# A change to a kernel

A Trainium2 kernel in raw Bass. Each change is traced through the code before it is run; then its result is given, and at the end why.

## The inputs

The reference program's inputs, by name, type and shape:

~~~text
L0_attn_x: float32 [8, 512, 128]
L0_attn_Wq: float32 [128, 128]
L0_attn_bq: float32 [128]
L0_attn_Wk: float32 [128, 128]
L0_attn_bk: float32 [128]
L0_attn_Wv: float32 [128, 128]
L0_attn_bv: float32 [128]
L0_attn_Wo: float32 [128, 128]
L0_attn_bo: float32 [128]
L0_attn_Wpk: float32 [128, 128]
L0_attn_bpk: float32 [128]
L0_attn_Wpq: float32 [128, 128]
L0_attn_bpq: float32 [128]
L0_attn_rel_emb: float32 [128, 128]
L0_ffn_W_r: float32 [128, 128]
L0_ffn_W_k: float32 [128, 128]
L0_ffn_W_v: float32 [128, 128]
L0_ffn_mu_r: float32 [128]
L0_ffn_mu_k: float32 [128]
L1_attn_Wq: float32 [128, 128]
L1_attn_Wk: float32 [128, 128]
L1_attn_Wv: float32 [128, 128]
L1_attn_u: float32 [16, 8]
L1_attn_v: float32 [16, 8]
L1_attn_Wo: float32 [128, 128]
L1_attn_bo: float32 [128]
L1_ffn_w1_w: float32 [512, 128]
L1_ffn_w1_s: float32 [512]
L1_ffn_w2_w: float32 [512, 128]
L1_ffn_w2_s: float32 [512]
L1_ffn_h1_w: float32 [512, 512]
L1_ffn_h1_s: float32 [512]
L1_ffn_h2_w: float32 [512, 512]
L1_ffn_h2_s: float32 [512]
L1_ffn_w3_w: float32 [128, 512]
L1_ffn_w3_s: float32 [128]
~~~

## The kernel

This version passes the check below. Parts that the changes do not touch are left out, as marked.

~~~python
from contextlib import ExitStack
import concourse.bass as bass
from concourse import mybir
F32 = mybir.dt.float32
BF16 = mybir.dt.bfloat16
U32 = mybir.dt.uint32
ALU = mybir.AluOpType
ACT = mybir.ActivationFunctionType
AX = mybir.AxisListType
B, T, C = 8, 512, 128
H = 16
DH = C // H
NT = T // 128
NHEAD = B * H
SPAN = 64
REL = 2 * SPAN
HID = 512
KH = HID // 128
EPS = 1e-5
Q_PART = [0, 0, 0, 1, 1, 2]
K_PART = [0, 1, 2, 0, 1, 0]
NTERM = len(Q_PART)
SR = NTERM * DH
R0 = SR + 3
R1 = 2 * SR
KHI, KLO, QLO, QHI = range(4)
GROUP = 4
NG = NHEAD // GROUP
UNROLL = 8
SCORE_AHEAD = 6
CORR_AHEAD, KEY_AHEAD, LOAD_AHEAD = 4, 6, 7
PITCH_A = SPAN + T + SPAN
PITCH_B = 3 * REL
WIN = 2 * REL
VC = DH + 1
VW = 32
BASE = 32
SCALE = {0: (3 * DH) ** -0.5, 1: DH ** -0.5}
def build(nc, t):
    top = ExitStack()
    with top:
        sems, held = {}, ExitStack()
        def sem(name):
            if name not in sems:
                sems[name] = held.enter_context(nc.semaphore(name))
            return sems[name]
        def start_phase():
            with nc.Block() as block:
                @block.sync
                def _(sp):
                    for handle in sems.values():
                        sp.sem_inc(handle, BASE)
        def end_phase():
            with nc.Block() as block:
                @block.sync
                def _(sp):
                    for handle in sems.values():
                        sp.sem_clear(handle)
            held.close()
            sems.clear()
        bank = [top.enter_context(nc.psum_tensor(f"bank{i}", [128, 512], F32)) for i in range(8)]
        def dram(name, shape, dt):
            return nc.dram_tensor(name, shape, dt, kind="Internal").ap()
# ... lines 64 to 70 left out
        def tables_phase():
            with ExitStack() as ctx:
                def sb(name, shape, dt=F32):
                    return ctx.enter_context(nc.sbuf_tensor(name, shape, dt))
# ... lines 75 to 85 left out
                rest, krest = sb("rest", [C, 2, REL]), sb("krest", [H, REL + T])
                ones, zeros = sb("ones", [SR, T], BF16), sb("zeros", [128, T], BF16)
                zf = sb("zf", [128, 3 * REL])
                bias = sb("bias", [C, 4])
# ... lines 90 to 93 left out
                with nc.Block() as block:
                    @block.sync
                    def _(sp):
# ... lines 97 to 112 left out
                        for i in range(3):
                            sp.dma_start(table[:, SR + i, 0:REL], kparts[i][:, 0:REL]).then_inc(s_out, 16)
                            sp.dma_start(table[:, SR + i, REL:2 * REL], zeros[0:H, 0:REL]).then_inc(s_out, 16)
                        for b in range(B):
                            own = slice(b * H, b * H + H)
                            sp.dma_start(stack[0][own, SR:R0, KLO, :], ones[:, :]).then_inc(s_out, 16)
                            sp.dma_start(stack[0][own, SR:R0, KHI, :], ones[:, :]).then_inc(s_out, 16)
                            sp.dma_start(stack[0][own, SR:R0, QLO, :], zeros[0:SR, :]).then_inc(s_out, 16)
                            for i in range(3):
                                sp.dma_start(stack[0][own, SR + i, QHI, :], kparts[i][:, REL:REL + T]).then_inc(s_out, 16)
                        n_out = 4 * (2 + 2 * NT) + 2 * NTERM + 6 + 6 * B
                        sp.wait_ge(s_out, BASE + 16 * n_out)
                    @block.tensor
                    def _(pe):
                        pe.wait_ge(s_in, BASE + 16 * 8)
                        pe.matmul(bank[0][:, 0:REL], wpk[:, :], relt[:, :], start=True, stop=True).then_inc(s_ps, 1)
                        pe.matmul(bank[1][:, 0:REL], wpq[:, :], relt[:, :], start=True, stop=True).then_inc(s_ps, 1)
                        pe.wait_ge(s_e, BASE + 4)
                        pe.matmul(bank[2][0:H, 0:REL + 1], negblock[:, :], e[:, :], start=True, stop=True).then_inc(s_kps, 1)
                    @block.scalar
                    def _(act):
                        act.wait_ge(s_in, BASE + 16 * 8)
                        nc.scalar.activation(sc[:, 0:1], cols[:, 0:1], ACT.Identity, scale=SCALE[0]).then_inc(s_col, 1)
                        nc.scalar.activation(sc[:, 1:2], cols[:, 3:4], ACT.Identity, scale=SCALE[0]).then_inc(s_col, 1)
                        act.wait_ge(s_ps, BASE + 2)
                        nc.scalar.activation(pk[:, :], bank[0][:, 0:REL], ACT.Identity, bias=cols[:, 2:3]).then_inc(s_pk, 1)
                        act.wait_ge(s_col, BASE + 2)
                        nc.scalar.activation(pq[:, :], bank[1][:, 0:REL], ACT.Identity, bias=sc[:, 1:2], scale=SCALE[0]).then_inc(s_pk, 1)
                    @block.vector
                    def _(v):
# ... lines 143 to 146 left out
                        v.wait_ge(s_pk, BASE + 2)
                        v.tensor_tensor(bias[:, QLO:QLO + 1], sc[:, 0:1], pq[:, 0:1], ALU.add).then_inc(s_d, 1)
                        v.tensor_tensor(bias[:, QHI:QHI + 1], sc[:, 0:1], pq[:, last:REL], ALU.add).then_inc(s_d, 1)
                        v.tensor_tensor(bias[:, KLO:KLO + 1], cols[:, 1:2], pk[:, 0:1], ALU.add).then_inc(s_d, 1)
                        v.tensor_tensor(bias[:, KHI:KHI + 1], cols[:, 1:2], pk[:, last:REL], ALU.add).then_inc(s_d, 1)
                        v.tensor_scalar(d[:, 0, :], pq[:, :], pq[:, 0:1], None, ALU.subtract).then_inc(s_d, 1)
# ... lines 153 to 180 left out
                part = [sb(f"part{i}", [C, 4, T], BF16) for i in range(3)]
                left = sb("left", [C, 4, T])
                vt = sb("vt", [128, H, NT, VC])
                n_out = 2 * NTERM + 1
# ... lines 185 to 189 left out
                with nc.Block() as block:
                    @block.sync
                    def _(sp):
# ... lines 193 to 195 left out
                        with sp.Fori(0, B) as b:
# ... lines 197 to 204 left out
                            for j in range(NTERM):
                                rows = slice(DH * j, DH * j + DH)
                                sp.dma_start(stack[0][own, rows, KHI:KLO + 1, :], part[K_PART[j]][:, KHI:KLO + 1, :]).then_inc(p_out, 16)
                                sp.dma_start(stack[0][own, rows, QLO:QHI + 1, :], part[Q_PART[j]][:, QLO:QHI + 1, :]).then_inc(p_out, 16)
                            sp.wait_ge(p_v, BASE + b + 1)
                            sp.sem_inc(held_off, 1)
# ... lines 211 to 214 left out
                    def _(pe):
                        pe.wait_ge(w_in, BASE + 16 * 4)
                        with pe.Fori(0, B) as b:
                            pe.wait_ge(x_in, BASE + 16 * b + 16)
                            pe.wait_ge(p_full, BASE + b)
                            pe.wait_ge(p_v, BASE + b)
                            pe.matmul(bank[0][:, :], wq[:, :], xt[:, :], start=True, stop=True).then_inc(p_ps, 1)
                            pe.matmul(bank[1][:, :], wk[:, :], xt[:, :], start=True, stop=True).then_inc(p_ps, 1)
                            for n in range(NT):
                                last = pe.matmul(bank[2][:, n * 128:(n + 1) * 128], xt[:, n * 128:(n + 1) * 128], wv[:, :],
                                                 start=True, stop=True)
                            last.then_inc(v_ps, 1)
                    @block.scalar
                    def _(act):
                        with act.Fori(0, B) as b:
                            act.wait_ge(p_ps, BASE + 2 * b + 2)
                            act.wait_ge(p_lo, BASE + b)
                            for arr, src, scale in ((QLO, 0, SCALE[0]), (QHI, 0, SCALE[0]), (KLO, 1, 1.0), (KHI, 1, 1.0)):
                                last = nc.scalar.activation(full[:, arr, :], bank[src][:, :], ACT.Identity,
                                                            bias=bias[:, arr:arr + 1], scale=scale)
                            last.then_inc(p_full, 1)
                            act.wait_ge(p_full, BASE + b + 1)
                            act.wait_ge(p_out, BASE + 16 * n_out * b)
                            nc.scalar.copy(part[0][:, :, :], full[:, :, :]).then_inc(p_hi, 1)
                    @block.vector
                    def _(v):
# ... lines 241 to 243 left out
                        with v.Fori(0, B) as b:
# ... lines 245 to 251 left out
                            v.wait_ge(p_hi, BASE + b + 1)
                            v.tensor_tensor(left[:, :, :], full[:, :, :], part[0][:, :, :], ALU.subtract).then_inc(p_rest, 1)
                            v.wait_ge(p_rest, BASE + b + 1)
                            v.tensor_copy(part[1][:, :, :], left[:, :, :]).then_inc(p_mid, 1)
                            v.wait_ge(p_mid, BASE + b + 1)
                            v.tensor_tensor(part[2][:, :, :], left[:, :, :], part[1][:, :, :], ALU.subtract).then_inc(p_lo, 1)
        def attention_phase(layer):
            rel = layer == 0
            with ExitStack() as ctx:
                def sb(name, shape, dt=F32):
                    return ctx.enter_context(nc.sbuf_tensor(f"a{layer}_{name}", shape, dt))
                def s(name):
                    return sem(f"a{layer}_{name}")
                rows = R0 if rel else R1
                stk = [sb(f"stk{i}", [rows, 4, T], BF16) for i in range(UNROLL)]
                vs = sb("vs", [128, GROUP * NT * VC + VW - VC])
                prob = [sb(f"prob{i}", [128, NT, T]) for i in range(2)]
                probt = [sb(f"probt{i}", [128, NT, T]) for i in range(GROUP)]
                negmax = [sb(f"negmax{i}", [128, NT]) for i in range(2)]
                ident = sb("ident", [128, 128])
                mask = sb("mask", [128, 128], U32)
                outs = sb("outs", [128, T])
                if rel:
                    tab = [sb(f"tab{i}", [R0, 2 * REL], BF16) for i in range(UNROLL)]
                    keyside = [sb(f"keyside{i}", [128, T]) for i in range(2)]
                    sheared = [sb(f"sheared{i}", [128, T]) for i in range(4)]
                    corr = [sb(f"corr{i}", [128, NT, REL]) for i in range(2)]
                    band = [sb(f"band{i}", [128, NT, WIN]) for i in range(2)]
                score = bank[0:4]
                other, rbank, tbank, cbank = bank[4:8]
                s_const, s_pad, held_off = s("const"), s("pad"), s("held_off")
                stk_in = [s(f"stk_in{i}") for i in range(UNROLL)]
                v_in = s("v_in")
                score_mm, fixed, mid_fixed, added, maxed, exped = (s(n) for n in ("score_mm", "fixed", "mid_fixed", "added", "maxed", "exped"))
                turned, copied, pv_mm, out_copied, out_written = (s(n) for n in ("turned", "copied", "pv_mm", "out_copied", "out_written"))
                if rel:
                    key_mm, key_copied, a_written, corr_mm, corr_copied, b_written = (
                        s(n) for n in ("key_mm", "key_copied", "a_written", "corr_mm", "corr_copied", "b_written"))
                    sheared_in = [s(f"sheared_in{i}") for i in range(4)]
                    band_in = [s(f"band_in{i}") for i in range(2)]
                poskey_in = s("poskey_in")
                class Head:
                    def __init__(self, i, at):
                        self.i, self.slot = i + at // UNROLL, at % UNROLL
                        self.n = UNROLL * i + at
                    def use(self, ring):
                        return (UNROLL // ring) * self.i + self.slot // ring
                def cut(n):
                    return min(T, 128 * n + (REL + SPAN if rel else 128))
                def fix_cols(n):
                    a = 128 * n + (SPAN if rel else 0)
                    return a, min(T, a + 128)
                def mid_cols(n):
                    return 128 * n + 1, min(T, 128 * n + 129)
                def win_cols(n):
                    a, e = 128 * n - SPAN, 128 * n - SPAN + WIN
                    return max(a, 0), min(e, T), max(a, 0) - a
                def hold(q, event, value):
                    q.wait_ge(event, BASE + value)
                    q.sem_inc(held_off, 1)
                per_stk = 32
                def head_load(sp, h):
                    j = h.slot
                    if rel:
                        sp.dma_start(stk[j][:, :, :], stack[0][h.n]).then_inc(stk_in[j], 16)
                        sp.dma_start(tab[j][:, :], table[h.n % H]).then_inc(stk_in[j], 16)
                    else:
                        sp.dma_start(stk[j][0:SR, KLO:QHI + 1, :], stack[1][h.n, 0:SR]).then_inc(stk_in[j], 16)
                        sp.dma_start(stk[j][SR:R1, QLO:QHI + 1, :], stack[1][h.n, SR:R1, 1:3, :]).then_inc(stk_in[j], 16)
                def shear_a_write(sp, h):
                    hold(sp, key_copied, h.n + 1)
                    sp.dma_start(shear_a[h.slot % 4, :, SPAN:SPAN + T], keyside[h.slot % 2][:, :]).then_inc(a_written, 16)
                def shear_a_read(sp, h):
                    hold(sp, a_written, 16 * (h.n + 1))
                    skew = bass.AP(shear_a.tensor, (h.slot % 4) * 128 * PITCH_A, [[PITCH_A + 1, 128], [1, T]])
                    sp.dma_start(sheared[h.slot % 4][:, :], skew).then_inc(sheared_in[h.slot % 4], 16)
                def shear_b_write(sp, h):
                    hold(sp, corr_copied, h.n + 1)
                    dst = shear_b[h.slot % 4].rearrange("(n p) c -> p n c", p=128)[:, :, REL:2 * REL]
                    sp.dma_start(dst, corr[h.slot % 2][:, :, :]).then_inc(b_written, 16)
                def shear_b_read(sp, h):
                    hold(sp, b_written, 16 * (h.n + 1))
                    skew = bass.AP(shear_b.tensor, (h.slot % 4) * T * PITCH_B + REL,
                                   [[PITCH_B - 1, 128], [128 * PITCH_B, NT], [1, WIN]])
                    sp.dma_start(band[h.slot % 2][:, :, :], skew).then_inc(band_in[h.slot % 2], 16)
                def sync_step(sp, i, j, left):
                    n = UNROLL * i + j
                    if rel and left > CORR_AHEAD:
                        shear_a_write(sp, Head(i, j + CORR_AHEAD + 1))
                    if rel and left > 1:
                        hold(sp, added, 4 * (n + 1))
                        shear_b_read(sp, Head(i, j + 2))
                    if rel and left > 2:
                        shear_b_write(sp, Head(i, j + 3))
                    if left > LOAD_AHEAD - 1:
                        hold(sp, maxed, 4 * n)
                        head_load(sp, Head(i, j + LOAD_AHEAD))
                    if rel and left > CORR_AHEAD:
                        shear_a_read(sp, Head(i, j + CORR_AHEAD + 1))
                start_phase()
                with nc.Block() as block:
                    @block.sync
                    def _(sp):
                        if rel:
                            head_load(sp, Head(0, 0))
                        sp.dma_start(vs[:, 0:GROUP * NT * VC], values[0]).then_inc(v_in, 16)
                        sp.dma_start(ident[:, :], t["ident"]).then_inc(s_const, 16)
                        sp.dma_start(mask[:, :], t[f"mask{layer}"]).then_inc(s_const, 16)
                        if not rel:
                            for i in range(UNROLL):
                                for j in range(NTERM):
                                    sp.dma_start(stk[i][SR + DH * j:SR + DH * j + DH, KLO, :],
                                                 t["poskey"][K_PART[j]]).then_inc(poskey_in, 16)
                        for j in range(1 if rel else 0, LOAD_AHEAD):
                            head_load(sp, Head(0, j))
                        if rel:
                            for j in range(4):
                                shear_a_write(sp, Head(0, j))
                                shear_a_read(sp, Head(0, j))
                            shear_b_write(sp, Head(0, 0))
                            shear_a_write(sp, Head(0, 4))
                            shear_a_read(sp, Head(0, 4))
                            shear_b_read(sp, Head(0, 0))
                            shear_b_write(sp, Head(0, 1))
                            shear_b_read(sp, Head(0, 1))
                            shear_b_write(sp, Head(0, 2))
                        with sp.Fori(0, NHEAD // UNROLL - 1) as i:
                            for j in range(UNROLL):
                                sync_step(sp, i, j, NHEAD)
                        for j in range(UNROLL):
                            sync_step(sp, NHEAD // UNROLL - 1, j, UNROLL - 1 - j)
                        sp.wait_ge(out_written, BASE + 16 * NG)
                    def score_tile(pe, h, n):
                        tile, k = 4 * h.n + n, stk[h.slot]
                        q = slice(128 * n, 128 * n + 128)
                        c = cut(n)
                        if n == 0:
                            pe.wait_ge(stk_in[h.slot], BASE + per_stk * (h.i + 1))
                        pe.wait_ge(exped, BASE + tile - 3)
                        lo = SR if rel else R1
                        pe.matmul(score[n][:, 0:c], k[0:lo, QLO, q], k[0:lo, KLO, 0:c], start=True, stop=True)
                        khi = KHI if rel else KLO
                        if c < T:
                            pe.matmul(score[n][:, c:T], k[:, QHI, q], k[:, khi, c:T], start=True, stop=True)
                        pe.wait_ge(fixed, BASE + tile)
                        if not rel:
                            pe.wait_ge(mid_fixed, BASE + tile)
                        a, e = fix_cols(n)
                        last = pe.matmul(other[:, 0:e - a], k[:, QHI, q], k[:, khi, a:e], start=True, stop=True)
                        if not rel:
                            a, e = mid_cols(n)
                            last = pe.matmul(other[:, 128:128 + e - a], k[0:SR, QLO, q], k[0:SR, KLO, a:e],
                                             start=True, stop=True)
                        last.then_inc(score_mm, 1)
                    def turn(pe, h, k):
                        if k == 0:
                            pe.wait_ge(exped, BASE + 4 * h.n + 4)
                        pe.wait_ge(copied, BASE + 4 * h.n + k)
                        for n in range(NT):
                            last = pe.transpose(tbank[:, n * 128:(n + 1) * 128], prob[h.slot % 2][:, n, k * 128:(k + 1) * 128], ident[:, :])
                        last.then_inc(turned, 1)
                    def weigh(pe, h, k):
                        if k == 0:
                            pe.wait_ge(v_in, BASE + 16 * (h.use(GROUP) + 1))
                            pe.wait_ge(out_copied, BASE + h.use(GROUP))
                        pe.wait_ge(copied, BASE + 4 * h.n + k + 1)
                        for j in range(GROUP):
                            at = VC * (NT * j + k)
                            pe.matmul(cbank[32 * j:32 * j + VW, :], vs[:, at:at + VW], probt[j][:, k, :],
                                      start=(k == 0), stop=(k == NT - 1)).then_inc(pv_mm, 1)
                    def key_side(pe, h, corrs):
                        pe.wait_ge(stk_in[h.slot], BASE + per_stk * (h.i + 1))
                        pe.wait_ge(key_copied, BASE + h.n)
                        pe.wait_ge(corr_copied, BASE + corrs)
                        pe.matmul(rbank[:, :], tab[h.slot][:, 0:REL], stk[h.slot][:, KLO, :], start=True, stop=True).then_inc(key_mm, 1)
                    def correction(pe, h, keys):
                        pe.wait_ge(sheared_in[h.slot % 4], BASE + 16 * (h.use(4) + 1))
                        pe.wait_ge(key_copied, BASE + keys)
                        pe.wait_ge(corr_copied, BASE + h.n)
                        for n in range(NT):
                            q = slice(128 * n, 128 * n + 128)
                            pe.matmul(rbank[:, q], sheared[h.slot % 4][:, q], ident[:, :], start=True, stop=False)
                            last = pe.matmul(rbank[:, q], stk[h.slot][0:SR, QLO, q], tab[h.slot][0:SR, REL:2 * REL], start=False, stop=True)
                        last.then_inc(corr_mm, 1)
                    def ahead(i, j, k, tiles):
                        return Head(i, j + (k + tiles) // NT), (k + tiles) % NT
                    def tensor_step(pe, i, j, left):
                        own = Head(i, j)
                        for k in range(NT):
                            if left >= (k + SCORE_AHEAD) // NT:
                                score_tile(pe, *ahead(i, j, k, SCORE_AHEAD))
                            turn(pe, own, k)
                            if k and j % GROUP == GROUP - 1:
                                weigh(pe, own, k - 1)
                            if rel and k == 1 and left >= KEY_AHEAD:
                                key_side(pe, Head(i, j + KEY_AHEAD), own.n + CORR_AHEAD)
                        if rel and left >= CORR_AHEAD:
                            keys = own.n + KEY_AHEAD + 1 if left >= KEY_AHEAD else NHEAD
                            correction(pe, Head(i, j + CORR_AHEAD), keys)
                        if j % GROUP == GROUP - 1:
                            weigh(pe, own, NT - 1)
                    @block.tensor
                    def _(pe):
                        pe.wait_ge(s_const, BASE + 32)
                        if not rel:
                            pe.wait_ge(poskey_in, BASE + 16 * UNROLL * NTERM)
                        if rel:
                            for j in range(KEY_AHEAD):
                                key_side(pe, Head(0, j), 0)
                            for j in range(CORR_AHEAD):
                                correction(pe, Head(0, j), KEY_AHEAD)
                        for n in range(SCORE_AHEAD):
                            score_tile(pe, *ahead(0, 0, 0, n))
                        pe.wait_ge(s_pad, BASE + 1)
                        with pe.Fori(0, NHEAD // UNROLL - 1) as i:
                            for j in range(UNROLL):
                                tensor_step(pe, i, j, NHEAD)
                        for j in range(UNROLL):
                            tensor_step(pe, NHEAD // UNROLL - 1, j, UNROLL - 1 - j)
                    def fix(v, h, n):
                        tile = 4 * h.n + n
                        v.wait_ge(score_mm, BASE + tile + 1)
                        a, e = fix_cols(n)
                        v.sem_inc(held_off, 1)
                        v.copy_predicated(score[n][:, a:e], mask[:, 0:e - a], other[:, 0:e - a]).then_inc(fixed, 1)
                        v.wait_ge(fixed, BASE + tile + 1)
                        if rel:
                            if n == 0:
                                v.wait_ge(band_in[h.slot % 2], BASE + 16 * (h.use(2) + 1))
                            a, e, w = win_cols(n)
                            v.tensor_tensor(score[n][:, a:e], score[n][:, a:e], band[h.slot % 2][:, n, w:w + e - a], ALU.add).then_inc(added, 1)
                            v.wait_ge(added, BASE + tile + 1)
                        else:
                            a, e = mid_cols(n)
                            v.sem_inc(held_off, 1)
                            v.copy_predicated(score[n][:, a:e], ident[:, 0:e - a].bitcast(U32), other[:, 128:128 + e - a]).then_inc(mid_fixed, 1)
                            v.wait_ge(mid_fixed, BASE + tile + 1)
                        if n == 0:
                            v.wait_ge(exped, BASE + 4 * (h.n - 1))
                        v.tensor_reduce(negmax[h.slot % 2][:, n:n + 1], score[n][:, :], AX.X, ALU.max, negate=True).then_inc(maxed, 1)
                    def key_out(v, h):
                        v.wait_ge(key_mm, BASE + h.n + 1)
                        v.wait_ge(a_written, BASE + 16 * (h.n - 1))
                        v.tensor_copy(keyside[h.slot % 2][:, :], rbank[:, :]).then_inc(key_copied, 1)
                    @block.vector
                    def _(v):
                        v.memset(vs[:, GROUP * NT * VC:], 0.0).then_inc(s_pad, 1)
                        v.wait_ge(s_const, BASE + 32)
                        if rel:
                            for j in range(KEY_AHEAD):
                                key_out(v, Head(0, j))
                        for n in range(SCORE_AHEAD):
                            fix(v, *ahead(0, 0, 0, n))
                        def vector_step(i, j, left):
                            for k in range(NT):
                                if left >= (k + SCORE_AHEAD) // NT:
                                    fix(v, *ahead(i, j, k, SCORE_AHEAD))
                                if rel and k == 1 and left >= KEY_AHEAD:
                                    key_out(v, Head(i, j + KEY_AHEAD))
                        with v.Fori(0, NHEAD // UNROLL - 1) as i:
                            for j in range(UNROLL):
                                vector_step(i, j, NHEAD)
                        for j in range(UNROLL):
                            vector_step(NHEAD // UNROLL - 1, j, UNROLL - 1 - j)
                    def exp_tile(act, h, n):
                        act.wait_ge(maxed, BASE + 4 * h.n + n + 1)
                        if n == 0:
                            act.wait_ge(turned, BASE + 4 * (h.n - 1))
                        nc.scalar.activation(prob[h.slot % 2][:, n, :], score[n][:, :], ACT.Exp,
                                             bias=negmax[h.slot % 2][:, n:n + 1]).then_inc(exped, 1)
                    def copy_turned(act, h, k):
                        act.wait_ge(turned, BASE + 4 * h.n + k + 1)
                        act.wait_ge(pv_mm, BASE + 16 * h.use(GROUP))
                        nc.scalar.copy(probt[h.slot % GROUP][:, k, :], tbank[:, :]).then_inc(copied, 1)
                    def corr_out(act, h):
                        act.wait_ge(corr_mm, BASE + h.n + 1)
                        act.wait_ge(b_written, BASE + 16 * (h.n - 1))
                        nc.scalar.copy(corr[h.slot % 2][:, :, :], rbank[:, :].rearrange("p (n r) -> p n r", n=NT)).then_inc(corr_copied, 1)
                    @block.scalar
                    def _(act):
                        if rel:
                            for j in range(CORR_AHEAD):
                                corr_out(act, Head(0, j))
                        for n in range(SCORE_AHEAD - 1):
                            exp_tile(act, *ahead(0, 0, 0, n))
                        def scalar_step(i, j, left):
                            own = Head(i, j)
                            for k in range(NT):
                                copy_turned(act, own, k)
                                if left >= (k + SCORE_AHEAD - 1) // NT:
                                    exp_tile(act, *ahead(i, j, k, SCORE_AHEAD - 1))
                            if rel and left >= CORR_AHEAD:
                                corr_out(act, Head(i, j + CORR_AHEAD))
                            if j % GROUP == GROUP - 1:
                                g = own.use(GROUP)
                                hold(act, pv_mm, 16 * (g + 1))
                                if left:
                                    act.dma_start(vs[:, 0:GROUP * NT * VC], values[g + 1]).then_inc(v_in, 16)
                                act.wait_ge(out_written, BASE + 16 * g)
                                nc.scalar.copy(outs[:, :], cbank[:, :]).then_inc(out_copied, 1)
                                hold(act, out_copied, g + 1)
                                act.dma_start(heads_out[bass.ts(g, GROUP)], outs[:, :]).then_inc(out_written, 16)
                        with act.Fori(0, NHEAD // UNROLL - 1) as i:
                            for j in range(UNROLL):
                                scalar_step(i, j, NHEAD)
                        for j in range(UNROLL):
                            scalar_step(NHEAD // UNROLL - 1, j, UNROLL - 1 - j)
        def dense_phase(layer):
            first = layer == 0
            with ExitStack() as ctx:
                def sb(name, shape, dt=F32):
                    return ctx.enter_context(nc.sbuf_tensor(f"d{layer}_{name}", shape, dt))
                def s(name):
                    return sem(f"d{layer}_{name}")
                loads = []
                def const(name, shape, src, dt=F32):
                    tile = sb(name, shape, dt)
                    loads.append((tile, src))
                    return tile
                ident = const("ident", [128, 128], t["ident"])
                wo = const("wo", [C, C], t["WoT"] if first else t["Wo"])
                bo = const("bo", [128, C], (t["bo"] if first else t["bo1"]).partition_broadcast(128))
                if first:
                    w_r, w_k, w_v = (const(n, [C, C], t[n]) for n in ("W_rT", "W_kT", "W_vT"))
# ... lines 576 to 587 left out
                    rot = sb("rot", [C, 4, T])
                    left = sb("left", [C, 4, T])
                    part = [sb(f"part{i}", [C, 4 * T + 2], BF16) for i in range(3)]
                    vt = sb("vt", [128, H, NT, VC])
                else:
                    w1, w2 = (const(n, [C, HID], t[n]) for n in ("w1T", "w2T"))
                    h1, h2 = (const(n, [128, KH, HID], t[n].rearrange("(k p) o -> p k o", p=128)) for n in ("h1T", "h2T"))
# ... lines 595 to 602 left out
                stats, mv = sb("stats", [128, NT, 6]), sb("mv", [128, NT, 2])
                veps, rstd, half = sb("veps", [128, NT]), sb("rstd", [128, NT]), sb("half", [128, NT])
                drop = sb("drop", [128, NT, C])
                c_in, ready, held_off = s("c_in"), s("ready"), s("held_off")
                e = {n: s(n) for n in (
                    "x_in", "head_in", "recip", "normed", "out_mm", "biased", "summed",
                    "st1", "mv1", "ve1", "rs1", "x1", "tr1", "xt1", "f_stored",
                    "st2", "mv2", "ve2", "rs2", "x2", "gated", "added")}
                if first:
                    e |= {n: s(n) for n in ("delta", "mixed", "k_mm", "r_mm", "kr", "kact", "sig", "kv_mm", "tr2", "xt2",
                                            "qk_mm", "v_mm", "qk", "r1", "r2", "rot", "hi", "left", "mid", "lo", "vt", "written")}
                else:
                    e |= {n: s(n) for n in ("w1_mm", "w2_mm", "silu", "ha", "h1_mm", "hb", "h2_mm", "hc", "o_mm")}
                def norm_vector(v, b, src, dst, i):
# ... lines 617 to 628 left out
                def norm_pool(p, b, i):
                    p.wait_ge(e[f"mv{i}"], BASE + b + 1)
                    p.sem_inc(held_off, 1)
                    p.tensor_scalar(veps[:, :], mv[:, :, 1], EPS, None, ALU.add).then_inc(e[f"ve{i}"], 1)
                    p.wait_ge(e[f"ve{i}"], BASE + b + 1)
                    p.tensor_tensor(rstd[:, :], veps[:, :], half[:, :], ALU.pow).then_inc(e[f"rs{i}"], 1)
                def flip(pe, dst, src, event):
                    for n in range(NT):
                        last = pe.transpose(dst[:, n * 128:(n + 1) * 128], src[:, n, :], ident[:, :])
                    last.then_inc(event, 1)
                def by_token(pe, dst, src, w, event):
                    for n in range(NT):
                        last = pe.matmul(dst[:, n * 128:(n + 1) * 128], src[:, n * 128:(n + 1) * 128], w, start=True, stop=True)
                    last.then_inc(event, 1)
                n_written = 5 * NTERM + 1
                uvs_in, fill = s("uvs_in"), s("fill")
                start_phase()
                with nc.Block() as block:
                    @block.sync
                    def _(sp):
                        for tile, src in loads:
                            dst = tile[:, :] if len(tile.shape) == 2 else tile[:, :, :]
                            sp.dma_start(dst, src).then_inc(c_in, 16)
                        with sp.Fori(0, B) as b:
# ... lines 653 to 659 left out
                            sp.dma_start(sums[:, :], rep).then_inc(e["head_in"], 16)
                            old = t["x"][b] if first else resid[b]
                            sp.dma_start(xin[:, :, :], old.rearrange("(n p) c -> p n c", p=128)).then_inc(e["x_in"], 16)
                            sp.wait_ge(e["x2"], BASE + b + 1)
# ... lines 664 to 685 left out
                    def _(pe):
                        pe.wait_ge(c_in, BASE + 16 * len(loads))
                        with pe.Fori(0, B) as b:
                            pe.wait_ge(e["normed"], BASE + b + 1)
# ... lines 690 to 695 left out
                            if first:
                                flip(pe, bank[1], x1, e["tr1"])
                                pe.wait_ge(e["mixed"], BASE + b + 1)
                                pe.matmul(bank[2][:, :], w_k[:, :], xk[:, :], start=True, stop=True).then_inc(e["k_mm"], 1)
                                pe.wait_ge(e["vt"], BASE + b)
                                by_token(pe, bank[3], xr, w_r[:, :], e["r_mm"])
# ... lines 702 to 707 left out
                                pe.matmul(bank[0][:, :], wq[:, :], xt2[:, :], start=True, stop=True)
                                pe.matmul(bank[1][:, :], wqs[:, :], xt2[:, :], start=True, stop=True).then_inc(e["qk_mm"], 1)
                                by_token(pe, bank[3], xt2, wv[:, :], e["v_mm"])
                            else:
                                flip(pe, bank[7], x1, e["tr1"])
                                pe.wait_ge(e["xt1"], BASE + b + 1)
                                for m in range(KH):
                                    col = slice(128 * m, 128 * m + 128)
                                    pe.matmul(bank[m][:, :], w1[:, col], xt1[:, 1:1 + T], start=True, stop=True).then_inc(e["w1_mm"], 1)
                                    pe.matmul(bank[4 + m][:, :], w2[:, col], xt1[:, 1:1 + T], start=True, stop=True).then_inc(e["w2_mm"], 1)
                                pe.wait_ge(e["ha"], BASE + KH * b + KH)
                                for m in range(KH):
# ... lines 720 to 736 left out
                    def _(p):
                        p.memset(half[:, :], -0.5).then_inc(ready, 1)
                        p.wait_ge(ready, BASE + 1)
                        with p.Fori(0, B) as b:
                            norm_pool(p, b, 1)
                            norm_pool(p, b, 2)
                            if first:
                                p.wait_ge(e["qk"], BASE + b + 1)
                                p.tensor_tensor(rot[:, 1, :], qv[:, 1, :], trig[:, 1, :], ALU.mult)
                                p.tensor_tensor(rot[:, 3, :], qv[:, 1, :], trig[:, 3, :], ALU.mult).then_inc(e["r1"], 1)
                    @block.scalar
                    def _(act):
                        act.wait_ge(c_in, BASE + 16 * len(loads))
                        if first:
                            nc.scalar.activation(uvs[:, :], uv[:, :], ACT.Identity, scale=SCALE[1]).then_inc(uvs_in, 1)
                            act.wait_ge(uvs_in, BASE + 1)
                        with act.Fori(0, B) as b:
                            act.wait_ge(e["tr1"], BASE + b + 1)
                            nc.scalar.copy(xt1[:, 1:1 + T], bank[1 if first else 7][:, :]).then_inc(e["xt1"], 1)
                            if first:
                                act.wait_ge(e["r_mm"], BASE + b + 1)
# ... lines 758 to 784 left out
                    def _(v):
                        if first:
# ... lines 787 to 790 left out
                            v.wait_ge(fill, BASE + 5)
                        v.wait_ge(c_in, BASE + 16 * len(loads))
                        with v.Fori(0, B) as b:
                            v.wait_ge(e["head_in"], BASE + 32 * b + 32)
# ... lines 795 to 831 left out
                            v.wait_ge(e["gated"], BASE + b + 1)
                            v.tensor_tensor(pre[:, :, :], drop[:, :, :], x1[:, :, :], ALU.add).then_inc(e["added"], 1)
                            v.wait_ge(e["added"], BASE + b + 1)
                            v.wait_ge(e["f_stored"], BASE + 16 * b)
                            norm_vector(v, b, pre, x2, 2)
                            if first:
# ... lines 838 to 852 left out
                                lf = left[:, :, :].rearrange("p a t -> p (a t)")
                                v.tensor_tensor(lf, flat, part[0][:, 0:4 * T], ALU.subtract).then_inc(e["left"], 1)
                                v.wait_ge(e["left"], BASE + b + 1)
                                v.tensor_copy(part[1][:, 0:4 * T], lf).then_inc(e["mid"], 1)
                                v.wait_ge(e["mid"], BASE + b + 1)
# ... lines 858 to 867 left out
def _tables(np):
# ... lines 869 to 876 left out
    left = key.copy()
# ... lines 878 to 881 left out
        left = left - (r << 16).astype(np.uint32).view(np.float32)
    p, c = np.arange(128)[:, None], np.arange(128)[None, :]
    block = -(np.arange(C)[:, None] // DH == np.arange(H)[None, :]).astype(np.float32)
    return {
        "ident": np.eye(128, dtype=np.float32), "mask0": (c >= p).astype(np.uint32), "mask1": (c >= p + 2).astype(np.uint32),
        "negblock": block, "trig": np.ascontiguousarray(np.tile(trig, (H, 1, 1)).astype(np.float32)),
        "poskey": np.stack(bits),
    }
def kernel(**inputs):
# ... lines 891 to 896 left out
    def tr(x):
        return np.ascontiguousarray(x.T)
    def col(x):
        return np.ascontiguousarray(x.reshape(C, 1))
# ... lines 901 to 919 left out
    for n, v in arrays.items():
        dt = BF16 if n == "poskey" else mybir.dt.from_np(v.dtype)
        if n == "poskey":
            t[n] = nc.dram_tensor("in_" + n, v.shape, mybir.dt.uint16, kind="ExternalInput").ap().bitcast(BF16)
        else:
            t[n] = nc.dram_tensor("in_" + n, v.shape, dt, kind="ExternalInput").ap()
    t["out"] = nc.dram_tensor("out_0", (B, T, C), F32, kind="ExternalOutput").ap()
# ... lines 927 to 930 left out
~~~

## The check

Each version is built for the chip and then run in the instruction-level simulator with its race detector on. The run must end, and the outputs must be finite and agree with the reference within bounds. A version can fail by a data race, a semaphore race, a deadlock, NaN or inf, wrong values, a read of memory that it has not written, or a refusal by the build. The simulator fills memory that was never written with NaN and refuses most reads of bytes that still belong to an earlier tile.

## Change 1, to the kernel above

~~~diff
--- before.py
+++ after.py
@@ -27,7 +27,7 @@
 GROUP = 4
 NG = NHEAD // GROUP
 UNROLL = 8
-SCORE_AHEAD = 6
+SCORE_AHEAD, EXP_AHEAD = 6, 5
 CORR_AHEAD, KEY_AHEAD, LOAD_AHEAD = 4, 6, 7
 PITCH_A = SPAN + T + SPAN
 PITCH_B = 3 * REL
@@ -278,7 +278,8 @@
                     corr = [sb(f"corr{i}", [128, NT, REL]) for i in range(2)]
                     band = [sb(f"band{i}", [128, NT, WIN]) for i in range(2)]
                 score = bank[0:4]
-                other, rbank, tbank, cbank = bank[4:8]
+                rbank, tbank, cbank = bank[5:8]
+                other = bank[4:5] if rel else bank[4:6]
                 s_const, s_pad, held_off = s("const"), s("pad"), s("held_off")
                 stk_in = [s(f"stk_in{i}") for i in range(UNROLL)]
                 v_in = s("v_in")
@@ -393,14 +394,13 @@
                         khi = KHI if rel else KLO
                         if c < T:
                             pe.matmul(score[n][:, c:T], k[:, QHI, q], k[:, khi, c:T], start=True, stop=True)
-                        pe.wait_ge(fixed, BASE + tile)
-                        if not rel:
-                            pe.wait_ge(mid_fixed, BASE + tile)
+                        oth = other[n % len(other)]
+                        pe.wait_ge(fixed if rel else mid_fixed, BASE + tile + 1 - len(other))
                         a, e = fix_cols(n)
-                        last = pe.matmul(other[:, 0:e - a], k[:, QHI, q], k[:, khi, a:e], start=True, stop=True)
+                        last = pe.matmul(oth[:, 0:e - a], k[:, QHI, q], k[:, khi, a:e], start=True, stop=True)
                         if not rel:
                             a, e = mid_cols(n)
-                            last = pe.matmul(other[:, 128:128 + e - a], k[0:SR, QLO, q], k[0:SR, KLO, a:e],
+                            last = pe.matmul(oth[:, 128:128 + e - a], k[0:SR, QLO, q], k[0:SR, KLO, a:e],
                                              start=True, stop=True)
                         last.then_inc(score_mm, 1)
                     def turn(pe, h, k):
@@ -468,24 +468,25 @@
                                 tensor_step(pe, i, j, NHEAD)
                         for j in range(UNROLL):
                             tensor_step(pe, NHEAD // UNROLL - 1, j, UNROLL - 1 - j)
-                    def fix(v, h, n):
-                        tile = 4 * h.n + n
-                        v.wait_ge(score_mm, BASE + tile + 1)
+                    def mix(v, h, n):
+                        v.wait_ge(score_mm, BASE + 4 * h.n + n + 1)
                         a, e = fix_cols(n)
                         v.sem_inc(held_off, 1)
-                        v.copy_predicated(score[n][:, a:e], mask[:, 0:e - a], other[:, 0:e - a]).then_inc(fixed, 1)
-                        v.wait_ge(fixed, BASE + tile + 1)
+                        v.copy_predicated(score[n][:, a:e], mask[:, 0:e - a], other[n % len(other)][:, 0:e - a]).then_inc(fixed, 1)
+                    def finish(v, h, n):
+                        v.wait_ge(fixed, BASE + 4 * h.n + n + 1)
                         if rel:
                             if n == 0:
                                 v.wait_ge(band_in[h.slot % 2], BASE + 16 * (h.use(2) + 1))
                             a, e, w = win_cols(n)
                             v.tensor_tensor(score[n][:, a:e], score[n][:, a:e], band[h.slot % 2][:, n, w:w + e - a], ALU.add).then_inc(added, 1)
-                            v.wait_ge(added, BASE + tile + 1)
                         else:
                             a, e = mid_cols(n)
                             v.sem_inc(held_off, 1)
-                            v.copy_predicated(score[n][:, a:e], ident[:, 0:e - a].bitcast(U32), other[:, 128:128 + e - a]).then_inc(mid_fixed, 1)
-                            v.wait_ge(mid_fixed, BASE + tile + 1)
+                            v.copy_predicated(score[n][:, a:e], ident[:, 0:e - a].bitcast(U32),
+                                              other[n % len(other)][:, 128:128 + e - a]).then_inc(mid_fixed, 1)
+                    def row_max(v, h, n):
+                        v.wait_ge(added if rel else mid_fixed, BASE + 4 * h.n + n + 1)
                         if n == 0:
                             v.wait_ge(exped, BASE + 4 * (h.n - 1))
                         v.tensor_reduce(negmax[h.slot % 2][:, n:n + 1], score[n][:, :], AX.X, ALU.max, negate=True).then_inc(maxed, 1)
@@ -501,11 +502,18 @@
                             for j in range(KEY_AHEAD):
                                 key_out(v, Head(0, j))
                         for n in range(SCORE_AHEAD):
-                            fix(v, *ahead(0, 0, 0, n))
+                            mix(v, *ahead(0, 0, 0, n))
+                            if n:
+                                row_max(v, *ahead(0, 0, 0, n - 1))
+                            finish(v, *ahead(0, 0, 0, n))
                         def vector_step(i, j, left):
                             for k in range(NT):
                                 if left >= (k + SCORE_AHEAD) // NT:
-                                    fix(v, *ahead(i, j, k, SCORE_AHEAD))
+                                    mix(v, *ahead(i, j, k, SCORE_AHEAD))
+                                if left >= (k + SCORE_AHEAD - 1) // NT:
+                                    row_max(v, *ahead(i, j, k, SCORE_AHEAD - 1))
+                                if left >= (k + SCORE_AHEAD) // NT:
+                                    finish(v, *ahead(i, j, k, SCORE_AHEAD))
                                 if rel and k == 1 and left >= KEY_AHEAD:
                                     key_out(v, Head(i, j + KEY_AHEAD))
                         with v.Fori(0, NHEAD // UNROLL - 1) as i:
@@ -532,14 +540,14 @@
                         if rel:
                             for j in range(CORR_AHEAD):
                                 corr_out(act, Head(0, j))
-                        for n in range(SCORE_AHEAD - 1):
+                        for n in range(EXP_AHEAD):
                             exp_tile(act, *ahead(0, 0, 0, n))
                         def scalar_step(i, j, left):
                             own = Head(i, j)
                             for k in range(NT):
                                 copy_turned(act, own, k)
-                                if left >= (k + SCORE_AHEAD - 1) // NT:
-                                    exp_tile(act, *ahead(i, j, k, SCORE_AHEAD - 1))
+                                if left >= (k + EXP_AHEAD) // NT:
+                                    exp_tile(act, *ahead(i, j, k, EXP_AHEAD))
                             if rel and left >= CORR_AHEAD:
                                 corr_out(act, Head(i, j + CORR_AHEAD))
                             if j % GROUP == GROUP - 1:
~~~

### Trace

1. The diff in order.
 - Constants: `EXP_AHEAD` = 5 is added; `SCORE_AHEAD` stays 6.
 - Banks: `rbank, tbank, cbank` = banks 5, 6, 7. `other` becomes a list: bank 4 for layer 0, banks 4 and 5 for layer 1.
 - `score_tile`: writes `other[n % len(other)]` and has one wait in place of one or two, on `fixed` or `mid_fixed`.
 - `fix` becomes `mix`, `finish` and `row_max`; these touch the score banks, `other`, `band`, `negmax` and the semaphores `fixed`, `mid_fixed`, `added`, `maxed`.
 - Vector prologue and `vector_step`: order mix(t), row_max(t-1), finish(t).
 - Scalar: `SCORE_AHEAD - 1` becomes `EXP_AHEAD`.

2. Names and shapes. `bank` is a Python list, so `bank[4:5]` has length 1 and `bank[4:6]` length 2. In `ahead`, `n` is a Python int, so the index is static. Every printed use of `other` is now indexed, and no call to `fix` remains. `EXP_AHEAD` equals the old value 5, so the scalar stream is identical. No SBUF tensor is added.

3. Does bank 5 have a second user in layer 1? `rbank` is used in `key_side`, `correction`, `key_out` and `corr_out`, all called only under `if rel`. The dense phases run in other blocks. Layer 1 score tiles use banks 0-3, transposes 6, `cbank` 7. Bank 5 is free there.

4. PE reuse of `other`, layer 0. The wait is `fixed >= BASE + tile + 1 - 1`, so BASE + tile, as before. Tile 5 waits for 5 increments, meaning mix(4) has completed. Only `mix` reads bank 4 in layer 0, since `finish` adds `band`. The overwrite is ordered.

5. PE reuse, layer 1. The wait is `mid_fixed >= BASE + tile - 1`.
 - Tile 0: value 31, already met by the 32 from `start_phase`. Tile 1: 32, met; it writes bank 5, unused so far.
 - Tile 2: 33, meaning finish(0) is complete; it rewrites bank 4, last used by tile 0.
 - Tile 511: 32 + 510, meaning finish(509); 509 and 511 share bank 5. Four tiles per head keep `n % 2` equal to tile parity.
 Is the read by `mix` of tile t-2 also ordered, with the `fixed` wait gone? `finish` begins with `v.wait_ge(fixed, BASE + 4 * h.n + n + 1)` before the copy that increments `mid_fixed`. That covers both reads.

6. Bank conflicts. While vector reads `other` of tile t in layer 1, PE may write tile t+1, which lies in the other bank. Tile t+2 needs `mid_fixed` = t+1. The Trainium skill on PSUM says two engines collide when they access the same bank and quadrant; here they use different banks. Score banks: PE writes bank t%4 after `exped >= BASE + tile - 3`, so exp(t-4) is complete. exp(t-4) waited for `maxed` = t-3, and row_max(t-4) waited for `added` or `mid_fixed` = t-3. All vector accesses of t-4 are therefore done, although row_max now comes one mix later.

7. Does the reordered vector stream lack a wait between dependent instructions?
 - mix(t) writes score t; row_max(t-1) reads score t-1, a different bank.
 - finish(t) rewrites score t after its wait for `fixed` = t+1.
 - mix(t+1) follows finish(t) with no wait for `added`; it touches score t+1 and `other` of t+1. In layer 1 that is the other bank from finish(t)'s read, and both are reads anyway.
 - row_max(t) waits for `added` or `mid_fixed` = t+1 before it reads.
 - `key_out` after finish uses bank 5 and `keyside`, with no shared bytes.
 The Trainium skill on VectorE warns that DRAIN does not make a read after a write on the same engine safe; each such pair here has its semaphore wait.

8. `negmax` and `band`. row_max at n=0 waits for `exped >= 4(h-1)`, which covers the exps of head h-2, the previous user of that slot. `band` is read in `finish`, after `band_in` at n=0; its refill holds on `added >= 4(n+1)`, meaning all four adds of that head. `stk` and `tab` refill on `maxed >= 4n`, which still implies score tile 4n-1 and its reads have completed.

9. Semaphore values. `fixed` is incremented once per mix and waited for by finish before the next mix. `added` and `mid_fixed` are incremented once per finish and waited for by row_max before the next finish. The counts rise one at a time from one engine, so no wait can be met by a mixture. `held_off` is never waited for.

10. Deadlock, prologue. Vector runs mix 0, finish 0, mix 1, row_max 0, finish 1, up to mix 5, row_max 4, finish 5. PE tile 4 needs `exped` = 1: exp(0) needs row_max(0), which needs finish(0), mix(1) and tile 1. Tile 5 needs exp(1), so row_max(1) after mix(2). Scalar's five exps need row_max(4), after mix(5); PE issues tile 5 in its prologue. All are supplied.

11. Deadlock, middle. In trip k of head h, PE issues score 4h+k+6 and then turn(h,k). Scalar does copy_turned(h,k), then exp(4h+k+5). That exp now needs row_max(4h+k+5), placed after mix(4h+k+6). Its score tile is issued before turn(h,k), so it does not wait on this exp. It needs `exped` = 4h+k+3, namely exp(4h+k+2), three slots earlier. At k=0, turn needs exp(4h+3), already in earlier slots. At k=3, row_max(4h+8) waits for `exped` = 4(h+1), also earlier.

12. Deadlock through layer 0's side chains. `key_out(h+6)` follows finish(4h+7), while row_max(4h+7) now comes after it. Does `key_side(h+6)` need that row_max? PE reaches it after turn(h,1), which needs copy_turned(h,0). It also needs `corr_copied` = h+4, from scalar step h-1, whose last exp is tile 4h+4, served by mix(4h+5) in vector step h-1. Neither needs row_max(4h+7). finish(4h+8) needs band of head h+2, read in sync step h after `added` = 4(h+1), well behind. Sync's `maxed` = 4n needs row_max(4n-1), which precedes finish(4n), itself far behind the needed point. No cycle appears.

13. Tail. With left=1 (head 126): k=0 runs mix 30, row_max 29, finish 30 (numbering within the last eight heads); k=1 runs mix 31, row_max 30, finish 31; k=2 has 8//4=2 so no mix, but 7//4=1 so row_max 31; k=3 none. With left=0 nothing runs. Every tile gets exactly one row_max, and scalar's last exp, at k=2 of head 126, matches it.

14. Operands and values. Both `copy_predicated` calls keep one data input in PSUM and the mask in SBUF, 4-byte output. Columns 0:e-a and, in layer 1, 128:128+e-a of each `other` bank are written with `start=True` before being read; the second range has last width 127 both where PE writes it and where vector reads it. The order of operations on each tile is still mask, then band or mid, then maximum.

15. Weighing. The riskiest new access is PE's write of `other` in layer 1, two tiles ahead with the `fixed` wait gone; `mid_fixed >= tile - 1` plus finish's own `fixed` wait closes it. The delayed row_max is the second risk, and the score tile issued ahead of each turn closes that. The omitted lines do not bear on this. The forecast is that the version passes.

Verdict before the run: it passes the check (chance of passing: 95 in 100).

### Result

The version passed the check.

## Why change 1 passed

A near version failed with a data race:

~~~text
PsumBankConflict: PSUM bank conflict (core 0): DVE READ(bank4) and the earlier PE WRITE(bank4) both use PSUM bank 4, partitions 0-31, and nothing orders them: the earlier instruction is PE instruction #95 and engine DVE is only synchronized with PE instructions through #92.
Prior Instruction I-1172 :  PE Matmult wait:S[a0_fixed]>=32 out=[dt.float32@bank4_set+256:[[512, 128], [1, 128]]] in=[dt.bfloat16@a0_stk0_set+192:[[2048, 51], [1, 128]], dt.bfloat16@a0_stk0_set+1664:[[2048, 51], [1, 128]]] start_tensor_calc=True stop_tensor_calc=True tile_size=(64, 128) tile_position=(0, 0)  update:S[a0_score_mm]++1
[cut]
~~~

From that version to this one (the hunks that bear on the fault; one other is left out):

~~~diff
--- before.py
+++ after.py
@@ -279,5 +279,6 @@
                     band = [sb(f"band{i}", [128, NT, WIN]) for i in range(2)]
                 score = bank[0:4]
-                other, rbank, tbank, cbank = bank[4:8]
+                rbank, tbank, cbank = bank[5:8]
+                other = bank[4:5] if rel else bank[4:6]
                 s_const, s_pad, held_off = s("const"), s("pad"), s("held_off")
                 stk_in = [s(f"stk_in{i}") for i in range(UNROLL)]
@@ -304,6 +305,4 @@
                 def mid_cols(n):
                     return 128 * n + 1, min(T, 128 * n + 129)
-                def half(n):
-                    return 256 * (n % 2)
                 def win_cols(n):
                     a, e = 128 * n - SPAN, 128 * n - SPAN + WIN
@@ -396,12 +395,11 @@
                         if c < T:
                             pe.matmul(score[n][:, c:T], k[:, QHI, q], k[:, khi, c:T], start=True, stop=True)
-                        pe.wait_ge(fixed, BASE + tile - 1)
-                        if not rel:
-                            pe.wait_ge(mid_fixed, BASE + tile - 1)
+                        oth = other[n % len(other)]
+                        pe.wait_ge(fixed if rel else mid_fixed, BASE + tile + 1 - len(other))
                         a, e = fix_cols(n)
-                        last = pe.matmul(other[:, half(n):half(n) + e - a], k[:, QHI, q], k[:, khi, a:e], start=True, stop=True)
+                        last = pe.matmul(oth[:, 0:e - a], k[:, QHI, q], k[:, khi, a:e], start=True, stop=True)
                         if not rel:
                             a, e = mid_cols(n)
-                            last = pe.matmul(other[:, half(n) + 128:half(n) + 128 + e - a], k[0:SR, QLO, q], k[0:SR, KLO, a:e],
+                            last = pe.matmul(oth[:, 128:128 + e - a], k[0:SR, QLO, q], k[0:SR, KLO, a:e],
                                              start=True, stop=True)
                         last.then_inc(score_mm, 1)
@@ -475,5 +473,5 @@
                         a, e = fix_cols(n)
                         v.sem_inc(held_off, 1)
-                        v.copy_predicated(score[n][:, a:e], mask[:, 0:e - a], other[:, half(n):half(n) + e - a]).then_inc(fixed, 1)
+                        v.copy_predicated(score[n][:, a:e], mask[:, 0:e - a], other[n % len(other)][:, 0:e - a]).then_inc(fixed, 1)
                     def finish(v, h, n):
                         v.wait_ge(fixed, BASE + 4 * h.n + n + 1)
@@ -487,5 +485,5 @@
                             v.sem_inc(held_off, 1)
                             v.copy_predicated(score[n][:, a:e], ident[:, 0:e - a].bitcast(U32),
-                                              other[:, half(n) + 128:half(n) + 128 + e - a]).then_inc(mid_fixed, 1)
+                                              other[n % len(other)][:, 128:128 + e - a]).then_inc(mid_fixed, 1)
                     def row_max(v, h, n):
                         v.wait_ge(added if rel else mid_fixed, BASE + 4 * h.n + n + 1)
~~~

The easiest place to break is the PE write of `other` for tile t+1 while vector still reads tile t. The near version kept both tiles in bank 4, in halves given by `half(n)`, and in layer 0 waited only for `fixed` at `BASE + tile - 1`. Its message shows this: the PE Matmult waits for `a0_fixed>=32` and writes `bank4_set+256`. Its operand offsets 192 and 1664 fit tile 1 of layer 0. BASE is 32, so that wait needs no `mix` to have completed. The DVE read is likely `mix` of tile 0, whose copy reads the other half of the bank. The bytes are disjoint, but the message's rule goes by bank and partitions, as does the Trainium skill's PSUM page.

Here `pe.wait_ge(fixed if rel else mid_fixed, BASE + tile + 1 - len(other))` gives layer 0 `BASE + tile`. Tile 1 waits for 33, after `mix(0)`. In layer 1 `other` is banks 4 and 5, so adjacent tiles use different banks. A bank is rewritten after `finish(t-2)`, which itself waited for `fixed`. Bank 5 is free there, since every `rbank` user runs only when `rel`. The later `row_max` stays safe through `exped` and its own wait on `added` or `mid_fixed`.

The trace in hindsight. Steps 4 to 6 decided it: layer 0 keeps the wait at `BASE + tile`, layer 1 alternates banks 4 and 5, and the wait inside `finish` covers the dropped `fixed` wait. Step 3 supplied the other half, that bank 5 has no second user in layer 1. The pass supports steps 10 to 13 on deadlock and the tail. None rested on left-out lines. The near version's layer 1 was not reported on by its run, and behaviour on the chip is not run.

To carry over. When a PSUM scratch area is double-buffered between PE and vector, check that the two buffers lie in different banks (or at least different quadrants), not just different columns, and that the relaxed wait count applies only where they do.
